# Gated causal cross-attention followed by an expert-choice mixture of experts

A Trainium2 kernel in raw Bass, and a series of changes to it. Each change is traced through the code, then its result is given.

`attention` runs 16 batches through a software pipeline in which every engine walks the same list from `steps` and semaphores count each job. Queries and keys are split into three bf16 parts, written to DRAM, and loaded back as six stacked blocks of 16 rows in `qs` and `ks`; two more rows carry the negated row maximum in `qs` and ones in `ks`. The tensor engine forms "max" scores that the vector engine reduces, then "sc" scores that the scalar engine exponentiates into `prob`, then "pv" products. GpSimd builds `ident` and the two masks at the start, counted by `consts`, and later splits `q` and `k` and computes part of the norms. `experts` then picks 128 token slots per expert and batch, gathers token rows, applies the gated feed-forward and adds the results into the output by indirect DMA.

## The inputs

The reference program's inputs, by name, type and shape:

~~~text
x: float32 [16, 512, 256]
ctx_1024: float32 [16, 1601, 256]
g_xattn: float32 [1]
g_ffn: float32 [1]
L0_xattn_Wq: float32 [256, 256]
L0_xattn_Wk: float32 [256, 256]
L0_xattn_Wv: float32 [256, 256]
L0_xattn_Wo: float32 [256, 256]
L0_xattn_bo: float32 [256]
L0_ffn_gate_w: float32 [8, 256]
L0_ffn_w_gate: float32 [8, 1024, 256]
L0_ffn_w_up: float32 [8, 1024, 256]
L0_ffn_w_down: float32 [8, 256, 1024]
~~~

## The kernel

This version passes the check below. Parts that the changes do not touch are left out, as marked.

~~~python
from contextlib import ExitStack
import concourse.bass as bass
from concourse import mybir
ALU = mybir.AluOpType
ACT = mybir.ActivationFunctionType
AX = mybir.AxisListType
F32 = mybir.dt.float32
BF16 = mybir.dt.bfloat16
U32 = mybir.dt.uint32
P = 128
BATCH = 16
T = 512
D = 256
HEADS = 16
HD = D // HEADS
NT = T // P
NH2 = D // P
GROUPS = 4
GH = HEADS // GROUPS
EXPERTS = 8
SLOTS = T // EXPERTS * 2
INNER = 1024
EPS = 1e-5
NEG = -1e30
PRODUCTS = [(c, rw, rs) for c in range(NH2) for rw, rs in ((0, 0), (0, 1), (1, 0))]
STACK = 6 * HD
ROWS = STACK + 2
MAX_UNITS = [(0, 0, 4), (1, 0, 2), (1, 2, 2)] + [(i, h, 1) for i in (2, 3) for h in range(GH)]
NMAX = len(MAX_UNITS)
SC_UNITS = []
for _h in (0, 2):
    SC_UNITS += [(_h, 1, (0,)), (_h, 1, (1, 3)), (_h + 1, 1, (0,)), (_h + 1, 1, (1, 3)), (_h, 2, (2,))]
NSC = len(SC_UNITS)
SC_BANK = [0, 1, 2, 0, 1, 2, 0, 1, 2, 1]
SC_BEFORE = [6 - NSC, 9 - NSC, 8 - NSC, 0, 1, 2, 3, 4, 5, 7]
PWIDTH = [T - P * j for j in range(NT)]
POFF = [0, 512, 1024, 896]
PALL = sum(PWIDTH)
def starts_job(p):
    return p[0] in JOBS_A_BATCH and (len(p) < 4 or p[3] == 0)
def steps(body):
    b = body
    order = []
    extra = {
        0: {0: [("pv", b - 1, 1, 0), ("ln1+", b + 1, 0)], 1: [("yt", b - 1, 0), ("pv", b - 1, 1, 1)],
            2: [("yt+", b - 1, 0), ("yb", b - 2, 1)],
            3: [("pv", b - 1, 1, 2), ("mrow", b - 1, 3), ("yb+", b - 2, 1)],
            4: [("mt+", b - 1, 3), ("mt", b - 1, 3)],
            5: [("pv", b - 1, 1, 3), ("o+", b - 2, 0), ("o", b - 2, 0, 0), ("o", b - 2, 0, 1), ("ln1+", b + 1, 1)],
            6: [("pv+", b - 1, 1)],
            7: [("o", b - 2, 1, 0), ("o", b - 2, 1, 1), ("o+", b - 2, 1), ("tx", b + 1, 0), ("tx+", b + 1, 0)],
            9: [("tx", b + 1, 1), ("tx+", b + 1, 1)], 10: [("yt", b - 1, 1), ("stack", b, 2)]},
# ... lines 53 to 73 left out
    }
    for g in range(GROUPS):
        sc = (b, g - 2) if g >= 2 else (b - 1, g + 2)
        for k in range(NMAX):
            order.append(("max", b, g, k))
            if k < NSC:
                order.append(("sc", *sc, k))
            order += extra[g].get(k, [])
    return [p for p in order if not isinstance(p[1], int) or 0 <= p[1] < BATCH]
def key(p):
    return (p[0], p[2] if len(p) > 2 else 0)
JOBS_A_BATCH = {"yt": 4, "yb": 2, "o": 2, "tx": 2, "tc": 2, "mt": 4, "q": 2, "k": 2, "xt": 2, "ll": 1, "lt": 1, "v": 2}
JOB_BANK = {job: i % 2 for i, job in enumerate(key(p) for p in steps(BATCH // 2) if starts_job(p))}
def count(b, per, k):
    return b * per + k
def wait(eng, s, value):
    if not isinstance(value, int) or value > 0:
        eng.wait_ge(s, value)
def wait_apart(eng, s, value, passed):
    wait(eng, s, value)
    if not isinstance(value, int):
        eng.sem_inc(passed, 1)
def flamingo(nc, x, ctx_kv, g_xattn, g_ffn, wq, wk, wv, wo, bo, gate_w, w_gate, w_up, w_down, out):
    with ExitStack() as stack:
        def sem(name):
            return stack.enter_context(nc.semaphore(name))
        def sb(ctx, name, shape, dt):
            return ctx.enter_context(nc.sbuf_tensor(name, shape, dt))
        bank = [stack.enter_context(nc.psum_tensor(f"bank{i}", [P, 512], F32)) for i in range(8)]
        max_bank, sc_bank, pv_bank, job_bank = bank[0:2], bank[2:5], bank[5], bank[6:8]
        q_dram = nc.dram_tensor("q_parts", [BATCH, 3, GROUPS, HD * GH, T], BF16, kind="Internal").ap()
        k_dram = nc.dram_tensor("k_parts", [BATCH, 3, GROUPS, HD * GH, T], BF16, kind="Internal").ap()
        tok_dram = nc.dram_tensor("tokens", [BATCH * T, 2 * D], BF16, kind="Internal").ap()
        ident = sb(stack, "ident", [P, P], F32)
        identb = sb(stack, "identb", [P, P], BF16)
        aff = sb(stack, "aff", [P, NT, EXPERTS * BATCH], F32)
        tanh_g = sb(stack, "tanh_g", [P, 2], F32)
        passed = {n: sem(f"passed_{n}") for n in ("dve", "pool", "sp")}
        with ExitStack() as ctx:
            attention(nc, ctx, stack, sb, sem, locals())
        with ExitStack() as ctx:
            experts(nc, ctx, sb, sem, locals())
def attention(nc, ctx, stack, sb, sem, g):
    x, ctx_kv, out = g["x"], g["ctx_kv"], g["out"]
    ident, identb, aff, tanh_g, passed = g["ident"], g["identb"], g["aff"], g["tanh_g"], g["passed"]
    max_bank, sc_bank, pv_bank, job_bank = g["max_bank"], g["sc_bank"], g["pv_bank"], g["job_bank"]
    q_dram, k_dram, tok_dram = g["q_dram"], g["k_dram"], g["tok_dram"]
    mask_qk = sb(ctx, "mask_qk", [P, P], BF16)
    mask_kq = sb(ctx, "mask_kq", [P, P], BF16)
    wT = {n: sb(ctx, f"{n}T", [P, 2, NH2, D], BF16) for n in ("wq", "wk", "wv", "wo")}
    gwT = sb(ctx, "gwT", [P, NH2, 32], F32)
    llT = sb(ctx, "llT", [P, P], F32)
    bias = sb(ctx, "bias", [P, D], F32)
    minus_half = sb(ctx, "minus_half", [P, NT], F32)
    x_t = sb(ctx, "x_t", [P, NT, D], F32)
    ctx_t = sb(ctx, "ctx_t", [P, NT, D], F32)
    res_t = sb(ctx, "res_t", [P, NT, D], F32)
    xn = sb(ctx, "xn", [P, NT, D], F32)
    xT = sb(ctx, "xT", [P, 2, NH2, T], BF16)
    cT = sb(ctx, "cT", [P, 2, NH2, T], BF16)
    parts = {"q": sb(ctx, "q_sb", [P, 3, NH2, T], BF16), "k": sb(ctx, "k_sb", [P, 3, NH2, T], BF16)}
    rest = sb(ctx, "rest", [P, 2, T], F32)
    qs = sb(ctx, "qs", [ROWS, GROUPS, GH, T], BF16)
    ks = sb(ctx, "ks", [ROWS, GROUPS, GH, T], BF16)
    prob = sb(ctx, "prob", [P, 2, GH, PALL], F32)
    v_new = sb(ctx, "v_new", [P, NT, D], F32)
    v_aug = sb(ctx, "v_aug", [P, NT, HEADS, 32], F32)
    mx = sb(ctx, "mx", [P, 2, GH, NT], F32)
    m_parts = sb(ctx, "m_sb", [GH * NT, 2, P], BF16)
    yT = sb(ctx, "yT", [P, T], F32)
    rden = sb(ctx, "rden", [P, NT, GH, 1], F32)
    yq = sb(ctx, "yq", [P, NT, D], F32)
    ynT = sb(ctx, "ynT", [P, 2, NH2, T], BF16)
    x1 = sb(ctx, "x1", [P, NT, D], F32)
    xn2 = sb(ctx, "xn2", [P, NT, D], F32)
    tok = sb(ctx, "tok", [P, NT, 2 * D], BF16)
    xn2T = sb(ctx, "xn2T", [P, NH2, T], F32)
    stats = {n: sb(ctx, f"{n}_stats", [P, NT, 6], F32) for n in ("ln1", "ln2")}
    mean_var = {n: sb(ctx, f"{n}_mv", [P, NT, 2], F32) for n in ("ln1", "ln2")}
    var_eps = {n: sb(ctx, f"{n}_ve", [P, NT], F32) for n in ("ln1", "ln2")}
    rstd = {n: sb(ctx, f"{n}_rstd", [P, NT], F32) for n in ("ln1", "ln2")}
    lmax = sb(ctx, "lmax", [P, NT, 1], F32)
    logit = sb(ctx, "logit", [P, NT, EXPERTS], F32)
    lexp = sb(ctx, "lexp", [P, NT, EXPERTS], F32)
    lsum = sb(ctx, "lsum", [P, NT, 1], F32)
    lrec = sb(ctx, "lrec", [P, NT, 1], F32)
    w_raw = {n: sb(ctx, f"{n}_raw", [P, NH2, D], F32) for n in ("wq", "wk", "wv", "wo")}
    gw_raw = sb(ctx, "gw_raw", [EXPERTS, D], F32)
    gates = sb(ctx, "gates", [P, 2], F32)
    bo_rep = sb(ctx, "bo_rep", [P, D], F32)
    w_loaded = {n: sem(f"{n}_loaded") for n in ("wq", "wk", "wv", "wo", "gate_w")}
    gates_loaded, consts, cast, turned, hi_taken, evac, tanh_done, bias_done = (
        sem(n) for n in ("gates_loaded", "consts", "cast", "turned", "hi_taken", "evac", "tanh_done", "bias_done"))
    order = [(n, o) for n in ("wq", "wk", "wv", "wo") for o in range(NH2)]
    CONSTS = 9
    def turned_weights(name, o, i, r, src_bank):
        dst, src = wT[name][:, r, i, o * P:(o + 1) * P], src_bank[:, i * P:(i + 1) * P]
        if name in ("wq", "wk"):
            dst = dst.rearrange("p (g d h) -> p g h d", g=2, h=GH)
            src = src.rearrange("p (g h d) -> p g h d", g=2, h=GH)
        return dst, src
    x_loaded, ctx_loaded, res_loaded = sem("x_loaded"), sem("ctx_loaded"), sem("res_loaded")
    stack_loaded = [sem(f"stack_loaded{i}") for i in range(GROUPS)]
    mrow_loaded = [sem(f"mrow_loaded{i}") for i in range(GROUPS)]
    stored = {n: sem(f"{n}_stored") for n in ("q", "k")}
    x1_stored, tok_stored = sem("x1_stored"), sem("tok_stored")
    filled = {n: sem(f"{n}_filled") for n in JOBS_A_BATCH}
    read = {n: sem(f"{n}_read") for n in JOBS_A_BATCH}
    hi_done = {n: sem(f"{n}_hi_done") for n in ("q", "k", "mt", "tx", "tc", "yb")}
    rest_split = sem("rest_split")
    max_filled, max_read = sem("max_filled"), sem("max_read")
    sc_filled, exp_done = sem("sc_filled"), sem("exp_done")
    pv_filled, pv_read = sem("pv_filled"), sem("pv_read")
    rden_done, vaug_done, res_done = sem("rden_done"), sem("vaug_done"), sem("res_done")
    ln_stats = {n: sem(f"{n}_stats_done") for n in ("ln1", "ln2")}
    ln_aggr = {n: sem(f"{n}_aggr_done") for n in ("ln1", "ln2")}
    ln_var = {n: sem(f"{n}_var_done") for n in ("ln1", "ln2")}
    ln_rstd = {n: sem(f"{n}_rstd_done") for n in ("ln1", "ln2")}
    ln_done = {n: sem(f"{n}_done") for n in ("ln1", "ln2")}
    tok_hi, tok_lo = sem("tok_hi"), sem("tok_lo")
    lmax_done, lexp_done, lsum_done, lrec_done, aff_done = (
        sem(n) for n in ("lmax_done", "lexp_done", "lsum_done", "lrec_done", "aff_done"))
    def rounds(eng, body):
        for b in (-1, 0, 1, 2):
            for p in steps(b):
                body(b, p)
        with eng.Fori(3, BATCH - 2) as b:
            for p in steps(b):
                body(b, p)
        for b in range(BATCH - 2, BATCH + 2):
            for p in steps(b):
                body(b, p)
    def free_bank(pe, b, p):
        mine = JOB_BANK[key(p)]
        jobs = [q for q in steps(b) if starts_job(q) and JOB_BANK[key(q)] == mine]
        at = [key(q) for q in jobs].index(key(p))
        if at:
            q = jobs[at - 1]
        else:
            q = [q for q in steps(b - 1) if starts_job(q) and JOB_BANK[key(q)] == mine]
            if not q:
                return
            q = q[-1]
        wait(pe, read[q[0]], count(q[1], JOBS_A_BATCH[q[0]], key(q)[1] + 1))
    with nc.Block() as block:
        @block.sync
        def _(sp):
            def hold(s, value):
                wait_apart(sp, s, value, passed["sp"])
            def load(b):
                hold(ln_done["ln1"], count(b, NT, 0))
# ... lines 225 to 227 left out
            def piece(body, p):
                kind, b = p[0], p[1]
                if kind == "load":
                    load(b)
                elif kind == "res":
                    hold(read["o"], count(b, 2, 0))
                    sp.dma_start(res_t[:, :, :], x[b].rearrange("(i p) d -> p i d", p=P)).then_inc(res_loaded, 16)
                elif kind in ("qstore", "kstore"):
                    n = kind[0]
                    hold(rest_split, count(b, 4, 2 if n == "q" else 4))
                    dram = (q_dram if n == "q" else k_dram)[b]
                    for t in range(NH2):
                        dst = dram[:, 2 * t:2 * t + 2, :, :].rearrange("r g c t -> (g c) r t")
                        sp.dma_start(dst, parts[n][:, :, t, :]).then_inc(stored[n], 16)
                elif kind == "stack":
                    gr = p[2]
                    hold(stored["q"], count(b, 32, 32))
                    hold(stored["k"], count(b, 32, 32))
                    hold(sc_filled, count(b, GROUPS * NSC, (gr + 1 - GROUPS) * NSC))
                    at = 0
                    for r in (3, 2, 1):
                        for i in range(r):
                            rows = slice(at + i * HD, at + (i + 1) * HD)
                            src = q_dram[b][i, gr].rearrange("(d h) t -> d (h t)", h=GH)
                            sp.dma_start(qs[rows, gr, :, :].rearrange("p h t -> p (h t)"), src)\
                                .then_inc(stack_loaded[gr], 16)
                            src = k_dram[b][3 - r, gr].rearrange("(d h) t -> d (h t)", h=GH)
                            sp.dma_start(ks[rows, gr, :, :].rearrange("p h t -> p (h t)"), src)\
                                .then_inc(stack_loaded[gr], 16)
                        at += r * HD
                elif kind == "mrow":
                    gr = p[2]
                    n = count(b, GROUPS, gr)
                    hold(read["mt"], n + 1)
                    hold(sc_filled, count(b, GROUPS * NSC, (gr + 1 - GROUPS) * NSC))
                    for r in range(2):
                        dst = qs[STACK + r:STACK + r + 1, gr, :, :].rearrange("p h (i q) -> p (h i) q", i=NT)
                        sp.dma_start(dst, m_parts[:, r, :]).then_inc(mrow_loaded[gr], 16)
                elif kind == "save":
                    hold(ln_stats["ln2"], count(b, NT, NT))
                    sp.dma_start(out[b].rearrange("(i p) d -> p i d", p=P), x1[:, :, :]).then_inc(x1_stored, 16)
                    hold(tok_lo, count(b, 1, 1))
                    if isinstance(b, int):
                        dst = tok_dram[b * T:(b + 1) * T, :]
                    else:
                        dst = tok_dram[bass.ts(b, T), :]
                    sp.dma_start(dst.rearrange("(i p) d -> p i d", p=P), tok[:, :, :]).then_inc(tok_stored, 16)
            def load_weights(n):
                sp.dma_start(w_raw[n][:, :, :], g[n].rearrange("(o p) i -> p o i", p=P)).then_inc(w_loaded[n], 16)
# ... lines 277 to 280 left out
            sp.dma_start(gw_raw[:, :], g["gate_w"]).then_inc(w_loaded["gate_w"], 16)
            sp.dma_start(bo_rep[:, :], g["bo"].partition_broadcast(P)).then_inc(gates_loaded, 16)
            sp.dma_start(gates[:, 0:1], g["g_xattn"].partition_broadcast(P)).then_inc(gates_loaded, 16)
            sp.dma_start(gates[:, 1:2], g["g_ffn"].partition_broadcast(P)).then_inc(gates_loaded, 16)
            rounds(sp, piece)
            sp.wait_ge(x1_stored, 16 * BATCH)
            sp.wait_ge(tok_stored, 16 * BATCH)
        @block.tensor
        def _(pe):
            pe.wait_ge(consts, CONSTS)
            for n, (name, o) in enumerate(order):
                pe.wait_ge(w_loaded[name], 16)
                if n >= 2:
                    pe.wait_ge(evac, n - 1)
                for i in range(NH2):
                    last = nc.tensor.transpose(job_bank[n % 2][:, i * P:(i + 1) * P],
                                               w_raw[name][:, o, i * P:(i + 1) * P], ident[:, :])
                last.then_inc(turned, 1)
            n = len(order)
            pe.wait_ge(w_loaded["gate_w"], 16)
            pe.wait_ge(evac, n - 1)
            for i in range(NH2):
                last = nc.tensor.transpose(job_bank[n % 2][:, i * EXPERTS:(i + 1) * EXPERTS],
                                           gw_raw[:, i * P:(i + 1) * P], ident[0:EXPERTS, 0:EXPERTS])
            last.then_inc(turned, 1)
            pe.wait_ge(evac, n + 1)
            pe.wait_ge(cast, 2)
            def piece(body, p):
                kind, b = p[0], p[1]
# ... lines 310 to 313 left out
                if kind == "max":
                    gr, k = p[2], p[3]
                    i, h0, nh = MAX_UNITS[k]
                    n = count(b, GROUPS * NMAX, gr * NMAX + k)
                    if k == 0:
                        wait(pe, stack_loaded[gr], count(b, 192, 192))
                    wait(pe, max_read, n - 1)
                    w = P * (i + 1)
                    dst = max_bank[(gr * NMAX + k) % 2]
                    for h in range(nh):
                        nc.tensor.matmul(dst[:, h * w:(h + 1) * w], qs[0:STACK, gr, h0 + h, i * P:(i + 1) * P],
                                         ks[0:STACK, gr, h0 + h, 0:w], start=True, stop=False)
                        last = nc.tensor.matmul(dst[:, h * w + w - P:(h + 1) * w], identb[:, :], mask_qk[:, :],
                                                start=False, stop=True)
                    last.then_inc(max_filled, 1)
                elif kind == "sc":
                    gr, k = p[2], p[3]
                    h0, nh, tiles = SC_UNITS[k]
                    if k == 0:
                        wait(pe, mrow_loaded[gr], count(b, 32, 32))
                    wait(pe, exp_done, count(b, GROUPS * NSC, gr * NSC + SC_BEFORE[k] + 1))
                    at = 0
                    for h in range(nh):
                        for j in tiles:
                            dst = sc_bank[SC_BANK[k]]
                            nc.tensor.matmul(dst[:, at:at + PWIDTH[j]], ks[:, gr, h0 + h, j * P:(j + 1) * P],
                                             qs[:, gr, h0 + h, j * P:T], start=True, stop=False)
                            last = nc.tensor.matmul(dst[:, at:at + P], identb[:, :], mask_kq[:, :],
                                                    start=False, stop=True)
                            at += PWIDTH[j]
                    last.then_inc(sc_filled, 1)
                elif kind == "pv":
                    gr, j = p[2], p[3]
                    n = count(b, GROUPS, gr)
                    if j == 0:
                        wait(pe, exp_done, (n + 1) * NSC)
                        wait(pe, vaug_done, count(b, 1, 1))
                        wait(pe, pv_read, n)
                    for h in range(GH):
                        last = nc.tensor.matmul(pv_bank[32 * h:32 * h + 32, j * P:T], v_aug[:, j, gr * GH + h, :],
                                                prob[:, gr % 2, h, POFF[j]:POFF[j] + PWIDTH[j]],
                                                start=(j == 0), stop=(j == NT - 1))
                    if j == NT - 1:
                        last.then_inc(pv_filled, 1)
                elif kind == "mt":
                    gr = p[2]
                    wait(pe, max_read, count(b, GROUPS * NMAX, (gr + 1) * NMAX))
                    nc.tensor.transpose(to[0:GH * NT, 0:P], mx[:, gr % 2, :, :].rearrange("p h i -> p (h i)"),
                                        ident[:, :]).then_inc(filled[kind], 1)
                elif kind == "yt":
                    wait(pe, pv_read, count(b, GROUPS, p[2] + 1))
                    for i in range(NT):
                        last = nc.tensor.transpose(to[:, i * P:(i + 1) * P], yT[:, i * P:(i + 1) * P], ident[:, :])
                    last.then_inc(filled[kind], 1)
                elif kind in ("yb", "tx", "tc", "xt"):
                    half = p[2]
                    src = {"yb": yq, "tx": xn, "tc": ctx_t, "xt": xn2}[kind]
                    if kind == "yb":
                        wait(pe, read["yt"], count(b, GROUPS, 2 * half + 2))
                    elif kind == "tx":
                        wait(pe, ln_done["ln1"], count(b, NT, NT))
# ... lines 375 to 378 left out
                    for i in range(NT):
                        last = nc.tensor.transpose(to[:, i * P:(i + 1) * P], src[:, i, half * P:(half + 1) * P],
                                                   ident[:, :])
                    last.then_inc(filled[kind], 1)
                elif kind in ("q", "k"):
# ... lines 384 to 387 left out
                    for n in range(3 * p[3], 3 * p[3] + 3):
                        c, rw, rs = PRODUCTS[n]
                        last = nc.tensor.matmul(to[:, :], wT["w" + kind][:, rw, c, t * P:(t + 1) * P],
                                                src[:, rs, c, :], start=(n == 0), stop=(n == len(PRODUCTS) - 1))
                    if p[3] == 1:
                        last.then_inc(filled[kind], 1)
                elif kind in ("v", "o"):
# ... lines 395 to 398 left out
                    for n, (c, rw, rs) in enumerate(PRODUCTS):
                        last = nc.tensor.matmul(to[:, i2 * D:(i2 + 1) * D], src[:, rs, c, i * P:(i + 1) * P],
                                                wT["w" + kind][:, rw, c, :], start=(n == 0),
                                                stop=(n == len(PRODUCTS) - 1))
# ... lines 403 to 412 left out
                elif kind == "lt":
                    wait(pe, read["ll"], count(b, 1, 1))
                    nc.tensor.transpose(to[:, 0:P], llT[:, :], ident[:, :]).then_inc(filled[kind], 1)
            rounds(pe, piece)
        @block.scalar
        def _(act):
            act.wait_ge(gates_loaded, 48)
            nc.scalar.activation(tanh_g[:, :], gates[:, :], ACT.Tanh).then_inc(tanh_done, 1)
            for n, (name, o) in enumerate(order):
                act.wait_ge(turned, n + 1)
                for i in range(NH2):
                    dst, src = turned_weights(name, o, i, 0, job_bank[n % 2])
                    last = nc.scalar.activation(dst, src, ACT.Copy)
                last.then_inc(hi_taken, 1)
            n = len(order)
            act.wait_ge(turned, n + 1)
            act.wait_ge(evac, n)
            nc.scalar.activation(gwT[:, :, 0:EXPERTS], job_bank[n % 2][:, 0:NH2 * EXPERTS].rearrange(
                "p (i c) -> p i c", i=NH2), ACT.Copy).then_inc(evac, 1)
            def piece(body, p):
                kind, b = p[0], p[1]
# ... lines 434 to 436 left out
                if kind == "sc":
# ... lines 438 to 440 left out
                    if k == 0:
                        wait(act, pv_filled, n - 1)
                    wait(act, sc_filled, n * NSC + k + 1)
                    w = sum(PWIDTH[j] for j in tiles)
                    nc.scalar.activation(prob[:, gr % 2, h0:h0 + nh, POFF[tiles[0]]:POFF[tiles[0]] + w],
                                         sc_bank[SC_BANK[k]][:, 0:nh * w].rearrange("p (h w) -> p h w", h=nh),
                                         ACT.Exp, scale=float(HD) ** -0.5).then_inc(exp_done, 1)
                elif kind == "pv+":
                    n = count(b, GROUPS, p[2])
# ... lines 450 to 488 left out
        def _(dve):
            def norm_stats(n, src, b, half):
                for i in (2 * half, 2 * half + 1):
                    nc.vector.bn_stats(stats[n][:, i, :], src[:, i, :]).then_inc(ln_stats[n], 1)
                if half == 0:
                    return
                wait_apart(dve, ln_stats[n], count(b, NT, NT), passed["dve"])
                for i in range(NT):
                    nc.vector.bn_aggr(mean_var[n][:, i, :], stats[n][:, i, :]).then_inc(ln_aggr[n], 1)
# ... lines 498 to 505 left out
            def piece(body, p):
# ... lines 507 to 510 left out
                if kind == "max":
# ... lines 512 to 514 left out
                    if k == 0:
                        wait(dve, filled["mt"], count(b, GROUPS, gr - 1))
                    wait(dve, max_filled, count(b, GROUPS * NMAX, gr * NMAX + k + 1))
                    nc.vector.tensor_reduce(mx[:, gr % 2, h0:h0 + nh, i], max_bank[(gr * NMAX + k) % 2][
                        :, 0:nh * w].rearrange("p (h w) -> p h w", h=nh), AX.X, ALU.max).then_inc(max_read, 1)
                elif kind == "mt+":
                    wait(dve, hi_done["mt"], count(b, GROUPS, p[2] + 1))
                    nc.vector.scalar_tensor_tensor(m_parts[:, 1, :], src[0:GH * NT, 0:P], -1.0, m_parts[:, 0, :],
                                                   ALU.mult, ALU.subtract).then_inc(read["mt"], 1)
# ... lines 524 to 571 left out
                elif kind == "vaug":
                    wait(dve, pv_filled, count(b, GROUPS, 0))
                    wait(dve, read["v"], count(b, 2, 2))
                    nc.vector.tensor_copy(v_aug[:, :, :, 0:HD],
                                          v_new[:, :, :].rearrange("p i (h d) -> p i h d", h=HEADS))\
                        .then_inc(vaug_done, 1)
                elif kind == "lt+":
# ... lines 579 to 592 left out
                    nc.vector.tensor_tensor(dst.rearrange("p i e o -> p i (e o)"), lexp[:, :, :],
                                            lrec[:, :, :].broadcast_to([P, NT, EXPERTS]),
                                            ALU.mult).then_inc(aff_done, 1)
            nc.vector.memset(ks[STACK:ROWS, :, :, :], 1.0).then_inc(cast, 1)
            dve.wait_ge(consts, CONSTS)
            nc.vector.tensor_copy(identb[:, :], ident[:, :]).then_inc(cast, 1)
            piece(-1, ("ln1", 0, 0))
            piece(-1, ("ln1", 0, 1))
            for n, (name, o) in enumerate(order):
                dve.wait_ge(hi_taken, n + 1)
                for i in range(NH2):
                    dst, src = turned_weights(name, o, i, 1, job_bank[n % 2])
                    hi, _ = turned_weights(name, o, i, 0, job_bank[n % 2])
                    last = nc.vector.tensor_tensor(dst, src, hi, ALU.subtract)
                last.then_inc(evac, 1)
            dve.wait_ge(gates_loaded, 48)
            dve.wait_ge(tanh_done, 1)
            nc.vector.tensor_scalar(bias[:, :], bo_rep[:, :], tanh_g[:, 0:1], None, ALU.mult).then_inc(bias_done, 1)
            rounds(dve, piece)
        @block.gpsimd
        def _(pool):
            def piece(body, p):
                kind, b = p[0], p[1]
                if kind in ("ln1", "ln2") and p[2] == 1:
                    wait(pool, ln_var[kind], count(b, 1, 1))
                    wait(pool, ln_done[kind], count(b, NT, 0))
                    nc.gpsimd.tensor_tensor(out=rstd[kind][:, :], in0=var_eps[kind][:, :], in1=minus_half[:, :],
                                            op=ALU.pow).then_inc(ln_rstd[kind], 1)
                elif kind in ("q+", "k+"):
                    job, t = kind[0], p[2]
                    wait_apart(pool, read[job], count(b, 2, t + 1), passed["pool"])
                    nc.gpsimd.tensor_copy(parts[job][:, 1, t, :], rest[:, t, :]).then_inc(part_mid, 1)
                    wait(pool, part_mid, count(b, 4, t + (2 if job == "k" else 0) + 1))
                    nc.gpsimd.tensor_tensor(out=parts[job][:, 2, t, :], in0=rest[:, t, :],
                                            in1=parts[job][:, 1, t, :], op=ALU.subtract).then_inc(rest_split, 1)
                elif kind == "res":
                    wait(pool, res_loaded, count(b, 16, 16))
                    nc.gpsimd.tensor_tensor(out=res_t[:, :, :], in0=res_t[:, :, :],
                                            in1=bias[:, :].unsqueeze(1).broadcast_to([P, NT, D]),
                                            op=ALU.add).then_inc(res_done, 1)
                elif kind == "xs":
                    wait(pool, ln_done["ln2"], count(b, NT, NT))
                    wait_apart(pool, tok_stored, count(b, 16, 0), passed["pool"])
                    nc.gpsimd.tensor_copy(tok[:, :, 0:D], xn2[:, :, :]).then_inc(tok_hi, 1)
                    wait(pool, tok_hi, count(b, 1, 1))
                    nc.gpsimd.tensor_tensor(out=tok[:, :, D:2 * D], in0=xn2[:, :, :], in1=tok[:, :, 0:D],
                                            op=ALU.subtract).then_inc(tok_lo, 1)
            part_mid = sem("part_mid")
            nc.gpsimd.memset(ident[:, :], 0.0).then_inc(consts, 1)
            nc.gpsimd.memset(mask_qk[:, :], 0.0).then_inc(consts, 1)
            nc.gpsimd.memset(mask_kq[:, :], 0.0).then_inc(consts, 1)
            nc.gpsimd.memset(gwT[:, :, EXPERTS:32], 0.0).then_inc(consts, 1)
            nc.gpsimd.memset(minus_half[:, :], -0.5).then_inc(consts, 1)
            nc.gpsimd.memset(v_aug[:, :, :, :], 1.0).then_inc(consts, 1)
            pool.wait_ge(consts, 6)
            nc.gpsimd.affine_select(out=ident[:, :], in_=ident[:, :], compare_op=ALU.not_equal, fill=1.0,
                                    base=0, pattern=[[-1, P]], channel_multiplier=1).then_inc(consts, 1)
            nc.gpsimd.affine_select(out=mask_qk[:, :], in_=mask_qk[:, :], compare_op=ALU.is_ge, fill=NEG,
                                    base=0, pattern=[[-1, P]], channel_multiplier=1).then_inc(consts, 1)
            nc.gpsimd.affine_select(out=mask_kq[:, :], in_=mask_kq[:, :], compare_op=ALU.is_ge, fill=NEG,
                                    base=0, pattern=[[1, P]], channel_multiplier=-1).then_inc(consts, 1)
            pool.wait_ge(consts, CONSTS)
            piece(-1, ("ln1", 0, 1))
            pool.wait_ge(bias_done, 1)
            rounds(pool, piece)
def experts(nc, ctx, sb, sem, g):
    ident, identb, aff, tanh_g, passed = g["ident"], g["identb"], g["aff"], g["tanh_g"], g["passed"]
    bank, tok_dram = g["bank"], g["tok_dram"]
    out_rows = g["out"].rearrange("b t d -> (b t) d")
    gate_bank, up_bank, y_bank, tok_bank, w_bank = bank[0:2], bank[2:4], bank[4:6], bank[6], bank[7]
    CHUNK = BATCH // 4
    CHUNKS = BATCH // CHUNK
    IT = INNER // P
    WJOBS = 12
    ROUNDS = SLOTS // 8
    work = sb(ctx, "work", [P, T], F32)
    top = sb(ctx, "top", [P, SLOTS], F32)
    top_at = sb(ctx, "top_at", [P, SLOTS], U32)
    top_atf = sb(ctx, "top_atf", [P, SLOTS], F32)
# ... lines 672 to 690 left out
    S = {n: sem(n) for n in names}
# ... lines 692 to 694 left out
    PARTS = ("gate", "up", "down")
# ... lines 696 to 728 left out
    BEFORE = ([("load", 0, 0, 0, n) for n in PARTS] + [("weights", 0, 0, 0, k) for k in range(WJOBS)]
# ... lines 730 to 732 left out
    AFTER = [("down", EXPERTS - 1, 1, CHUNKS - 1, s) for s in range(CHUNK)]
    def is_first(e):
        return isinstance(e, int) and e == 0
    def weights_bank(e, k):
        return tok_bank if is_first(e) and k % 2 else w_bank
    def weights_dst(par, r, k):
        part, q = PARTS[k // 4], k % 4
        if part == "down":
            return w_out[:, par, r, 2 * q:2 * q + 2, :].rearrange("p i d -> p (i d)")
        return w_in[part][:, par, r, q // 2, (q % 2) * 512:(q % 2 + 1) * 512]
    with nc.Block() as block:
        @block.sync
        def _(sp):
            src = {"gate": g["w_gate"], "up": g["w_up"], "down": g["w_down"]}
            def piece(p):
                if p[0] == "load":
                    _, e, _, _, n = p
                    wait(sp, S["w_turned"], (e - 1) * WJOBS + 4 * (PARTS.index(n) + 1))
                    sp.dma_start(w_raw[n][:, :, :], src[n][e].rearrange("(o p) i -> p o i", p=P))\
                        .then_inc(raw_loaded[n], 16)
            run(sp, piece, BEFORE, AFTER)
        @block.gpsimd
        def _(pool):
            nc.gpsimd.iota(batch_base[:, :], pattern=[[0, EXPERTS], [T, BATCH]], base=0, channel_multiplier=0,
                           allow_small_or_imprecise_dtypes=True).then_inc(S["base_made"], 1)
            def piece(p):
                kind, e, par, c = p[:4]
                n = e * CHUNKS + c
                if kind == "weights" and is_first(e):
                    k = p[4]
                    wait(pool, S["w_copied"], k + 1)
                    wait(pool, S["w_hi"], k + 1)
                    nc.gpsimd.tensor_tensor(out=weights_dst(par, 1, k), in0=h32[:, k % 2, :],
                                            in1=weights_dst(par, 0, k), op=ALU.subtract).then_inc(S["w_lo"], 1)
                elif kind == "gather":
                    s = p[4]
                    if s == 0:
                        wait(pool, S["row_now_made"], e + 1)
                        wait_apart(pool, S["tok_turned"], (n - 1) * CHUNK, passed["pool"])
                    nc.gpsimd.indirect_dma_start(
                        rows[:, c % 2, s, :], None, tok_dram[:, :],
                        bass.IndirectOffsetOnAxis(ap=row_now[:, par, CHUNK * c + s:CHUNK * c + s + 1], axis=0))\
                        .then_inc(gathered[c % 2][s], 16)
                elif kind == "down":
                    s = p[4]
                    wait_apart(pool, S["y_read"], n * CHUNK + s + 1, passed["pool"])
                    nc.gpsimd.indirect_dma_start(
                        out_rows, bass.IndirectOffsetOnAxis(
                            ap=row_now[:, par, CHUNK * c + s:CHUNK * c + s + 1], axis=0),
                        y[:, c % 2, s, :], None, compute_op=ALU.add).then_inc(scattered[c % 2][s], 16)
            run(pool, piece, BEFORE, AFTER)
            for i in range(2):
                for s in range(CHUNK):
                    pool.wait_ge(scattered[i][s], 16 * EXPERTS * CHUNKS // 2)
        @block.tensor
        def _(pe):
# ... lines 789 to 791 left out
            def piece(p):
# ... lines 793 to 811 left out
                elif kind == "columns" and is_first(e):
                    pe.wait_ge(S["at_float"], 1)
                    pe.wait_ge(S["top_found"], ROUNDS)
                    nc.tensor.transpose(gate_bank[1][:, 0:P], top_atf[:, :], ident[:, :])
                    nc.tensor.transpose(gate_bank[1][:, P:2 * P], top[:, :], ident[:, :]).then_inc(S["top_turned"], 1)
                elif kind == "tok":
                    s = p[4]
# ... lines 819 to 858 left out
            def piece(p):
                kind, e, par, c = p[:4]
                n = e * CHUNKS + c
                if kind == "weights":
                    k = p[4]
                    wait(act, S["w_turned"], e * WJOBS + k + 1)
                    if k == 0:
                        wait(act, S["up_filled"], (e - 1) * CHUNKS * IT)
                    if k == 8:
                        wait(act, S["down_done"], (e - 1) * CHUNKS * CHUNK)
                    if is_first(e):
                        wait(act, S["w_lo"], k - 1)
                        nc.scalar.activation(h32[:, k % 2, :], weights_bank(e, k)[:, :], ACT.Copy)\
                            .then_inc(S["w_copied"], 1)
                    nc.scalar.activation(weights_dst(par, 0, k), weights_bank(e, k)[:, :], ACT.Copy)\
                        .then_inc(S["w_hi"], 1)
                elif kind == "up":
                    it = p[4]
                    m = n * IT + it
                    wait(act, S["gate_filled"], m + 1)
                    wait(act, S["h_done"], m - 1)
                    nc.scalar.activation(silu[:, it % 2, :], gate_bank[it % 2][:, :], ACT.Silu)\
                        .then_inc(S["silu_done"], 1)
                    wait(act, S["h_done"], m + 1)
                    if it == 0:
                        wait(act, S["down_done"], (n - 1) * CHUNK)
                    nc.scalar.activation(h[:, c % 2, 0, it, :], h32[:, it % 2, :], ACT.Copy).then_inc(S["h_hi"], 1)
                elif kind == "down":
                    s = p[4]
                    if s % 2 == 0:
                        wait(act, S["down_done"], n * CHUNK + s + 2)
                    wait(act, scattered[c % 2][s], (e * 2 + c // 2) * 16)
                    col = CHUNK * c + s
                    nc.scalar.activation(y[:, c % 2, s, :], y_bank[s // 2][:, (s % 2) * D:(s % 2 + 1) * D],
                                         ACT.Copy, scale=gate_now[:, par, col:col + 1]).then_inc(S["y_read"], 1)
            run(act, piece, BEFORE, AFTER)
        @block.vector
        def _(dve):
# ... lines 897 to 899 left out
            for r in range(ROUNDS):
                at = slice(8 * r, 8 * r + 8)
                nc.vector.max(top[:, at], work[:, :]).then_inc(S["top_found"], 1)
                dve.wait_ge(S["top_found"], r + 1)
                nc.vector.max_index(top_at[:, at], top[:, at], work[:, :]).then_inc(S["top_located"], 1)
                dve.wait_ge(S["top_located"], r + 1)
                if r < ROUNDS - 1:
                    nc.vector.match_replace(work[:, :], top[:, at], work[:, :], -1.0).then_inc(S["top_taken"], 1)
                    dve.wait_ge(S["top_taken"], r + 1)
            nc.vector.tensor_copy(top_atf[:, :], top_at[:, :]).then_inc(S["at_float"], 1)
            def piece(p):
                kind, e, par, c = p[:4]
                n = e * CHUNKS + c
                if kind == "weights" and not is_first(e):
                    k = p[4]
                    wait(dve, S["w_hi"], e * WJOBS + k + 1)
                    nc.vector.tensor_tensor(weights_dst(par, 1, k), w_bank[:, :], weights_dst(par, 0, k),
                                            ALU.subtract).then_inc(S["w_lo"], 1)
                elif kind == "columns":
                    if is_first(e):
                        dve.wait_ge(S["top_turned"], 1)
                        dve.wait_ge(S["base_made"], 1)
                        nc.vector.tensor_tensor(row_of[:, :], gate_bank[1][:, 0:P], batch_base[:, :], ALU.add)\
                            .then_inc(S["row_made"], 1)
                        nc.vector.tensor_scalar(gating[:, :], gate_bank[1][:, P:2 * P], tanh_g[:, 1:2], None,
                                                ALU.mult).then_inc(S["gating_made"], 1)
                        dve.wait_ge(S["row_made"], 1)
                        dve.wait_ge(S["gating_made"], 1)
                    for s in range(CHUNK):
                        wait(dve, scattered[1][s], (e - 1) * 2 * 16)
                    cols = slice(e * BATCH, (e + 1) * BATCH) if isinstance(e, int) else bass.ds(e * BATCH, BATCH)
                    nc.vector.tensor_copy(row_now[:, par, :], row_of[:, cols]).then_inc(S["row_now_made"], 1)
                    nc.vector.tensor_copy(gate_now[:, par, :], gating[:, cols]).then_inc(S["gate_now_made"], 1)
                elif kind == "tok":
                    s = p[4]
                    wait(dve, S["tok_turned"], n * CHUNK + s + 1)
                    if s == 0:
                        wait(dve, S["up_filled"], (n - 1) * IT)
                    dst = tokT[:, c % 2, :, :, s * P:(s + 1) * P].rearrange("p r d t -> p (r d) t")
                    nc.vector.tensor_copy(dst, tok_bank[:, :].bitcast(BF16)[:, 0:4 * P].rearrange(
                        "p (j t) -> p j t", j=4)).then_inc(S["tok_read"], 1)
                elif kind == "up":
                    it = p[4]
                    m = n * IT + it
                    wait(dve, S["silu_done"], m + 1)
                    wait(dve, S["up_filled"], m + 1)
                    wait(dve, S["h_lo"], m - 1)
                    nc.vector.tensor_tensor(h32[:, it % 2, :], up_bank[it % 2][:, :], silu[:, it % 2, :], ALU.mult)\
                        .then_inc(S["h_done"], 1)
                    wait(dve, S["h_hi"], m + 1)
                    nc.vector.tensor_tensor(h[:, c % 2, 1, it, :], h32[:, it % 2, :], h[:, c % 2, 0, it, :],
                                            ALU.subtract).then_inc(S["h_lo"], 1)
            run(dve, piece, BEFORE, AFTER)
INPUTS = ["x", "ctx_1024", "g_xattn", "g_ffn", "L0_xattn_Wq", "L0_xattn_Wk", "L0_xattn_Wv", "L0_xattn_Wo",
          "L0_xattn_bo", "L0_ffn_gate_w", "L0_ffn_w_gate", "L0_ffn_w_up", "L0_ffn_w_down"]
def kernel(**inputs):
# ... lines 956 to 960 left out
    for name in INPUTS:
        a = np.ascontiguousarray(inputs[name])
        arrays[f"in_{name}"] = a
        args.append(nc.dram_tensor(f"in_{name}", a.shape, mybir.dt.from_np(a.dtype), kind="ExternalInput").ap())
    args.append(nc.dram_tensor("out_0", (BATCH, T, D), F32, kind="ExternalOutput").ap())
# ... lines 966 to 969 left out
~~~

## The check

Each version is built for the chip and then run in the instruction-level simulator with its race detector on. The run must end, and the outputs must be finite and agree with the reference within bounds. A version can fail by a data race (a PSUM bank conflict among them), a semaphore race, a deadlock, NaN or inf, wrong values, a read of memory that it has not written, or a refusal by the build. The simulator fills memory that was never written with NaN and refuses most reads of bytes that still belong to an earlier tile.

## Change 1, to the kernel above

~~~diff
--- before.py
+++ after.py
@@ -162,10 +162,10 @@
     gates = sb(ctx, "gates", [P, 2], F32)
     bo_rep = sb(ctx, "bo_rep", [P, D], F32)
     w_loaded = {n: sem(f"{n}_loaded") for n in ("wq", "wk", "wv", "wo", "gate_w")}
-    gates_loaded, consts, cast, turned, hi_taken, evac, tanh_done, bias_done = (
-        sem(n) for n in ("gates_loaded", "consts", "cast", "turned", "hi_taken", "evac", "tanh_done", "bias_done"))
+    gates_loaded, consts, cast, turned, hi_taken, evac, tanh_done, bias_done, tails = (
+        sem(n) for n in ("gates_loaded", "consts", "cast", "turned", "hi_taken", "evac", "tanh_done", "bias_done", "tails"))
     order = [(n, o) for n in ("wq", "wk", "wv", "wo") for o in range(NH2)]
-    CONSTS = 9
+    CONSTS = 7
     def turned_weights(name, o, i, r, src_bank):
         dst, src = wT[name][:, r, i, o * P:(o + 1) * P], src_bank[:, i * P:(i + 1) * P]
         if name in ("wq", "wk"):
@@ -182,7 +182,7 @@
     hi_done = {n: sem(f"{n}_hi_done") for n in ("q", "k", "mt", "tx", "tc", "yb")}
     rest_split = sem("rest_split")
     max_filled, max_read = sem("max_filled"), sem("max_read")
-    sc_filled, exp_done = sem("sc_filled"), sem("exp_done")
+    sc_filled, exp_done, masked = sem("sc_filled"), sem("exp_done"), sem("masked")
     pv_filled, pv_read = sem("pv_filled"), sem("pv_read")
     rden_done, vaug_done, res_done = sem("rden_done"), sem("vaug_done"), sem("res_done")
     ln_stats = {n: sem(f"{n}_stats_done") for n in ("ln1", "ln2")}
~~~

The change lowers `CONSTS` from 9 to 7 and creates two semaphores, `tails` and `masked`, to which no instruction refers. Two things are to be checked: whether every reader of `ident`, `mask_qk` and `mask_kq` is ordered after the `affine_select` that finishes the buffer when waits on `consts` stop at 7, and whether the kernel's semaphores, with `tails` and `masked` added, stay within the available number.

GpSimd increments `consts` nine times: six memsets, then, behind `pool.wait_ge(consts, 6)`, the selects on `ident`, `mask_qk` and `mask_kq`. The Trainium skill, GPSIMD Engine Reference, says a core starts an instruction after finishing its share of the one before, and completion needs all eight cores. The seventh increment is therefore `ident`'s, and the transposes and the copy into `identb` read it finished. The first "max" matmul follows `wait(pe, stack_loaded[gr], count(b, 192, 192))`. Those loads follow `hold(stored["q"], count(b, 32, 32))`, and the stores follow `hold(rest_split, count(b, 4, 2 if n == "q" else 4))`. GpSimd increments `rest_split` from instructions queued behind both mask selects, so the masks are complete. The "sc" matmuls come later in the same program order.

The three `passed` and those of `attention` make 89 semaphores. The printed lines of `experts` use 24 names in `S`, three in `raw_loaded` and 16 in `gathered` and `scattered`. With `tails` and `masked` these are 134, against 256 in hardware, and no wait names the two.

Verdict: it passes the check.

Result: the version passed the check.

## Change 2, to the kernel above

~~~diff
--- before.py
+++ after.py
@@ -165,7 +165,7 @@
     gates_loaded, consts, cast, turned, hi_taken, evac, tanh_done, bias_done = (
         sem(n) for n in ("gates_loaded", "consts", "cast", "turned", "hi_taken", "evac", "tanh_done", "bias_done"))
     order = [(n, o) for n in ("wq", "wk", "wv", "wo") for o in range(NH2)]
-    CONSTS = 9
+    CONSTS = 7
     def turned_weights(name, o, i, r, src_bank):
         dst, src = wT[name][:, r, i, o * P:(o + 1) * P], src_bank[:, i * P:(i + 1) * P]
         if name in ("wq", "wk"):
~~~

The change lowers `CONSTS`, the count of `consts` for which the tensor, vector and GpSimd engines wait, from 9 to 7, while the GpSimd setup still makes nine increments. Two things are to be checked: whether `ident` is complete when `consts` reaches 7, and whether every matmul that reads `mask_qk` or `mask_kq` is ordered after its `affine_select` by some other chain of waits.

The setup issues six memsets with `.then_inc(consts, 1)`, waits for 6, and then issues `affine_select` on `ident`, `mask_qk` and `mask_kq` in that order. The Trainium skill, GPSIMD Engine Reference, states that each core takes the next instruction when its share of the last is done, and that completion needs all eight cores. Increment seven thus belongs to `ident`. The first transposes and `nc.vector.tensor_copy(identb[:, :], ident[:, :])` wait for 7 and read it complete. GpSimd's next piece reads `minus_half`, which is among the six memsets.

The batch 0 "q+" instructions stand behind the selects on GpSimd, so `rest_split` at 2 implies both masks are written. The sync engine holds for that 2 before storing `q`, then for 32 on `stored["q"]` before "stack". Twelve loads of 16 bring `stack_loaded[0]` to 192, the count the tensor engine awaits before its first "max" matmul. The first "sc" stands after it in `steps`, and the Trainium skill, TensorE: Matmul & The Clock Gate, says matmuls start in program order. Every mask read is ordered.

Verdict: it passes the check.

Result: the version passed the check.

## Change 3, on top of change 2

~~~diff
--- before.py
+++ after.py
@@ -31,6 +31,8 @@
 for _h in (0, 2):
     SC_UNITS += [(_h, 1, (0,)), (_h, 1, (1, 3)), (_h + 1, 1, (0,)), (_h + 1, 1, (1, 3)), (_h, 2, (2,))]
 NSC = len(SC_UNITS)
+MASK_ORDER = [0, 1, 3, 2]
+MASKED_AFTER = {7: (0,), 8: (1, 3), 9: (2,)}
 SC_BANK = [0, 1, 2, 0, 1, 2, 0, 1, 2, 1]
 SC_BEFORE = [6 - NSC, 9 - NSC, 8 - NSC, 0, 1, 2, 3, 4, 5, 7]
 PWIDTH = [T - P * j for j in range(NT)]
@@ -119,7 +121,6 @@
     max_bank, sc_bank, pv_bank, job_bank = g["max_bank"], g["sc_bank"], g["pv_bank"], g["job_bank"]
     q_dram, k_dram, tok_dram = g["q_dram"], g["k_dram"], g["tok_dram"]
     mask_qk = sb(ctx, "mask_qk", [P, P], BF16)
-    mask_kq = sb(ctx, "mask_kq", [P, P], BF16)
     wT = {n: sb(ctx, f"{n}T", [P, 2, NH2, D], BF16) for n in ("wq", "wk", "wv", "wo")}
     gwT = sb(ctx, "gwT", [P, NH2, 32], F32)
     llT = sb(ctx, "llT", [P, P], F32)
@@ -133,8 +134,8 @@
     cT = sb(ctx, "cT", [P, 2, NH2, T], BF16)
     parts = {"q": sb(ctx, "q_sb", [P, 3, NH2, T], BF16), "k": sb(ctx, "k_sb", [P, 3, NH2, T], BF16)}
     rest = sb(ctx, "rest", [P, 2, T], F32)
-    qs = sb(ctx, "qs", [ROWS, GROUPS, GH, T], BF16)
-    ks = sb(ctx, "ks", [ROWS, GROUPS, GH, T], BF16)
+    qs = sb(ctx, "qs", [P, GROUPS, GH, T], BF16)
+    ks = sb(ctx, "ks", [P, GROUPS, GH, T], BF16)
     prob = sb(ctx, "prob", [P, 2, GH, PALL], F32)
     v_new = sb(ctx, "v_new", [P, NT, D], F32)
     v_aug = sb(ctx, "v_aug", [P, NT, HEADS, 32], F32)
@@ -182,7 +183,7 @@
     hi_done = {n: sem(f"{n}_hi_done") for n in ("q", "k", "mt", "tx", "tc", "yb")}
     rest_split = sem("rest_split")
     max_filled, max_read = sem("max_filled"), sem("max_read")
-    sc_filled, exp_done = sem("sc_filled"), sem("exp_done")
+    sc_filled, exp_done, masked = sem("sc_filled"), sem("exp_done"), sem("masked")
     pv_filled, pv_read = sem("pv_filled"), sem("pv_read")
     rden_done, vaug_done, res_done = sem("rden_done"), sem("vaug_done"), sem("res_done")
     ln_stats = {n: sem(f"{n}_stats_done") for n in ("ln1", "ln2")}
@@ -336,17 +337,15 @@
                     for h in range(nh):
                         for j in tiles:
                             dst = sc_bank[SC_BANK[k]]
-                            nc.tensor.matmul(dst[:, at:at + PWIDTH[j]], ks[:, gr, h0 + h, j * P:(j + 1) * P],
-                                             qs[:, gr, h0 + h, j * P:T], start=True, stop=False)
-                            last = nc.tensor.matmul(dst[:, at:at + P], identb[:, :], mask_kq[:, :],
-                                                    start=False, stop=True)
+                            last = nc.tensor.matmul(dst[:, at:at + PWIDTH[j]], ks[:, gr, h0 + h, j * P:(j + 1) * P],
+                                                    qs[:, gr, h0 + h, j * P:T], start=True, stop=True)
                             at += PWIDTH[j]
                     last.then_inc(sc_filled, 1)
                 elif kind == "pv":
                     gr, j = p[2], p[3]
                     n = count(b, GROUPS, gr)
+                    wait(pe, masked, n * NT + MASK_ORDER.index(j) + 1)
                     if j == 0:
-                        wait(pe, exp_done, (n + 1) * NSC)
                         wait(pe, vaug_done, count(b, 1, 1))
                         wait(pe, pv_read, n)
                     for h in range(GH):
@@ -630,6 +629,13 @@
                     nc.gpsimd.tensor_tensor(out=res_t[:, :, :], in0=res_t[:, :, :],
                                             in1=bias[:, :].unsqueeze(1).broadcast_to([P, NT, D]),
                                             op=ALU.add).then_inc(res_done, 1)
+                elif kind == "sc" and p[3] in MASKED_AFTER:
+                    gr, k = p[2], p[3]
+                    wait_apart(pool, exp_done, count(b, GROUPS, gr) * NSC + k + 1, passed["pool"])
+                    for j in MASKED_AFTER[k]:
+                        block = prob[:, gr % 2, :, POFF[j]:POFF[j] + P]
+                        nc.gpsimd.affine_select(out=block, in_=block, compare_op=ALU.is_ge, fill=0.0, base=0,
+                                                pattern=[[0, GH], [1, P]], channel_multiplier=-1).then_inc(masked, 1)
                 elif kind == "xs":
                     wait(pool, ln_done["ln2"], count(b, NT, NT))
                     wait_apart(pool, tok_stored, count(b, 16, 0), passed["pool"])
@@ -640,17 +646,14 @@
             part_mid = sem("part_mid")
             nc.gpsimd.memset(ident[:, :], 0.0).then_inc(consts, 1)
             nc.gpsimd.memset(mask_qk[:, :], 0.0).then_inc(consts, 1)
-            nc.gpsimd.memset(mask_kq[:, :], 0.0).then_inc(consts, 1)
             nc.gpsimd.memset(gwT[:, :, EXPERTS:32], 0.0).then_inc(consts, 1)
             nc.gpsimd.memset(minus_half[:, :], -0.5).then_inc(consts, 1)
             nc.gpsimd.memset(v_aug[:, :, :, :], 1.0).then_inc(consts, 1)
-            pool.wait_ge(consts, 6)
+            pool.wait_ge(consts, 5)
             nc.gpsimd.affine_select(out=ident[:, :], in_=ident[:, :], compare_op=ALU.not_equal, fill=1.0,
                                     base=0, pattern=[[-1, P]], channel_multiplier=1).then_inc(consts, 1)
             nc.gpsimd.affine_select(out=mask_qk[:, :], in_=mask_qk[:, :], compare_op=ALU.is_ge, fill=NEG,
                                     base=0, pattern=[[-1, P]], channel_multiplier=1).then_inc(consts, 1)
-            nc.gpsimd.affine_select(out=mask_kq[:, :], in_=mask_kq[:, :], compare_op=ALU.is_ge, fill=NEG,
-                                    base=0, pattern=[[1, P]], channel_multiplier=-1).then_inc(consts, 1)
             pool.wait_ge(consts, CONSTS)
             piece(-1, ("ln1", 0, 1))
             pool.wait_ge(bias_done, 1)
~~~

The change replaces the `mask_kq` matmuls by `affine_select` on `prob` after the exponential, counted by `masked`, and allocates `qs` and `ks` with `P` partitions. Two things are to be checked: whether the `masked` waits order each "pv" read after the exponentials and selects of its tile, and whether every partition that "sc" matmuls read through `ks[:, gr, ...]` and `qs[:, gr, ...]` has been written.

Tile 0 is exponentiated in units 0, 2, 5 and 7, tiles 1 and 3 in units 1, 3, 6 and 8, and tile 2 in units 4 and 9. `MASKED_AFTER` places each select at its tile's last unit, behind `exp_done` at `n` × 10 + `k` + 1. Four selects per group count tiles 0, 1, 3, 2, so `MASK_ORDER.index(j) + 1` gives 1, 2, 4 and 3 for tiles 0 to 3. Each "pv" read is ordered.

The "stack" loads fill partitions 0 to 95 of `ks`, six blocks of 16, and `nc.vector.memset(ks[STACK:ROWS, :, :, :], 1.0)` fills 96 and 97. The "sc" matmul reads `ks[:, gr, h0 + h, j * P:(j + 1) * P]`, now 128 partitions, and 98 to 127 lie outside those writes. The first "sc" unit reads unwritten memory in its stationary operand; a chip would add leftover data to the scores.

`mx` is taken under `mask_qk`, so exponents above the diagonal lose their bound, but the select puts 0.0 in place of their results. The activation waits on `sc_filled`, which this matmul's unit increments, so the read of `ks` comes first.

Verdict: it reads memory that it has not written, or goes out of bounds.

Result: the version read memory that it had not written, or went out of bounds.

~~~text
RuntimeError: Attempt to read data for sbuf tensor ks (id: 29) accessed memory that's partially uninitialized
~~~
